# A change to a kernel

A Trainium2 kernel in Tile. Each change is traced through the code before it is run; then its result is given, and at the end why.

## The inputs

From the reference program:

~~~python
kernel_name = 'mk_pixart_resid_d1_seqx_r4_7ef65d'
~~~

The reference program's inputs, by name, type and shape:

~~~text
x: float32 [16, 128, 256]
ctx_1024: float32 [16, 128, 256]
cond_1024: float32 [16, 256]
L0_xcond_ln1_w: float32 [256]
L0_xcond_ln1_b: float32 [256]
L0_xcond_ln2_w: float32 [256]
L0_xcond_ln2_b: float32 [256]
L0_xcond_Wq: float32 [1024, 256]
L0_xcond_Wkv: float32 [2048, 256]
L0_xcond_Wo: float32 [256, 1024]
L0_ffn_router_DE: float32 [256, 8]
L0_ffn_w1_eDF: float32 [8, 256, 704]
L0_ffn_w3_eDF: float32 [8, 256, 704]
L0_ffn_w2_eFD: float32 [8, 704, 256]
L0_ffn_ws1_DF: float32 [256, 704]
L0_ffn_ws3_DF: float32 [256, 704]
L0_ffn_ws2_FD: float32 [704, 256]
~~~

## The kernel

This version passes the check below. Parts that the changes do not touch are left out, as marked.

~~~python
from contextlib import ExitStack
import concourse.bass as bass
import concourse.tile as tile
from concourse import mybir
from concourse.bass import ds, ts
from concourse.masks import make_identity
from concourse._compat import with_exitstack
F32 = mybir.dt.float32
I32 = mybir.dt.int32
AF = mybir.ActivationFunctionType
ALU = mybir.AluOpType
AX = mybir.AxisListType
PSUM = bass.MemoryType.PSUM
Offset = bass.IndirectOffsetOnAxis
P = 128
# ... lines 16 to 37 left out
):
    nc = tc.nc
    B, S, D = x.shape
    INNER = wq_t.shape[1]
    E, F = w1.shape[0], w1.shape[2]
    HD = 64
    H = INNER // HD
    NP = H // 2
    DC = D // P
    NG = B // 2
    FC = F // P
    FR = F - FC * P
# ... lines 50 to 52 left out
    TB = 2 * P
    BL = 32
    NB = P // BL
    NF = FC + 1
# ... lines 57 to 63 left out
    const = ctx.enter_context(tc.tile_pool(name="const", bufs=1))
    keep = ctx.enter_context(tc.tile_pool(name="keep", bufs=1, side="right"))
    mwork = ctx.enter_context(tc.tile_pool(name="mwork", bufs=2, side="right"))
    ps_s = ctx.enter_context(tc.tile_pool(name="ps_s", bufs=2, space=PSUM))
    ps_m = ctx.enter_context(tc.tile_pool(name="ps_m", bufs=3, space=PSUM))
    ps_o = ctx.enter_context(tc.tile_pool(name="ps_o", bufs=1, space=PSUM))
# ... lines 70 to 80 left out
    idle = mwork.tile([P, FC + 1, TB], F32, tag="mid", name="idle")
    nc.vector.memset(idle[:, 0, :], 0.0)
    idle_ps = ps_m.tile([P, TB], F32, tag="mm", name="idle_ps")
# ... lines 84 to 89 left out
    zero = mwork.tile([P, TB], F32, tag="sl", name="zero")
# ... lines 91 to 93 left out
    x_rows = tc.dram_tile([NT, D], F32, name="x_rows")
    h_rows = tc.dram_tile([NT + 1, D], F32, name="h_rows")
    s_rows = tc.dram_tile([NT + 1, D], F32, name="s_rows")
    hT = keep.tile([P, DC, NT], F32, name="hT")
    scores = const.tile([P, B, E], F32, name="scores")
    def newton(pool, v, n, tag):
        half = pool.tile([P, n], F32, tag=tag + "h", name=tag + "h")
        nc.vector.tensor_scalar(half, v, -0.5, None, ALU.mult)
        seed = pool.tile([P, n], I32, tag=tag + "s", name=tag + "s")
        nc.vector.tensor_scalar(seed, v.bitcast(I32), 1, None, ALU.logical_shift_right)
        yi = pool.tile([P, n], I32, tag=tag + "i", name=tag + "i")
        nc.vector.tensor_scalar(yi, seed, -1.0, RSQRT_SEED, ALU.mult, ALU.add)
        y = yi.bitcast(F32)
        for k in range(3):
            a = pool.tile([P, n], F32, tag=tag + "a", name=tag + "a")
            nc.vector.tensor_tensor(a, y, y, ALU.mult)
            nc.vector.tensor_tensor(a, a, half, ALU.mult)
            y1 = pool.tile([P, n], F32, tag=f"{tag}y{k}", name=f"{tag}y{k}")
# ... lines 112 to 119 stand in the diff
        w13 = shared["w13"] = w13.rearrange("p (c f) -> p c f", c=DC)
        a1 = ws1.rearrange("(c p) f -> p c f", p=P)
        a3 = ws3.rearrange("(c p) f -> p c f", p=P)
        nc.gpsimd.dma_start(out=w13[:, :, 0:F], in_=a1)
        nc.gpsimd.dma_start(out=w13[:, :, F : F + FR], in_=a3[:, :, FC * P : F])
        nc.gpsimd.dma_start(out=w13[:, :, F + FR : 2 * F], in_=a3[:, :, 0 : FC * P])
    def load_shared_down():
        wd = shared["wd"] = keep.tile([P, FC + 1, D], F32, name="wsd")
        nc.gpsimd.dma_start(
            out=wd[:, 0:FC, :], in_=ws2[0 : FC * P, :].rearrange("(c p) d -> p c d", p=P)
        )
        nc.gpsimd.memset(wd[0 : P - FR, FC, :], 0.0)
        nc.gpsimd.dma_start(out=wd[P - FR : P, FC, :], in_=ws2[FC * P : F, :])
    def product(t, ps, col):
        for c in range(DC):
            nc.tensor.matmul(
                ps,
                lhsT=shared["w13"][:, c, ds(col, P)],
                rhs=hT[:, c, ts(t, TB)],
# ... lines 139 to 141 left out
    def hidden(t, mid, f):
        sl = mwork.tile([P, TB], F32, tag="sl", name=f"sl_{t}_{f}")
        if f < FC:
            ps = ps_m.tile([P, 2, TB], F32, tag="mm", name=f"p_{t}_{f}")
# ... lines 146 to 148 left out
            nc.vector.tensor_tensor(mid[:, f, :], ps[:, 1, :], sl, ALU.mult)
            return
        ps = ps_m.tile([P, TB], F32, tag="mm", name=f"pr_{t}")
        product(t, ps, FC * P)
        nc.scalar.activation(sl[P - FR : P, :], ps[0:FR, :], AF.Silu)
        nc.vector.tensor_tensor(
            mid[P - FR : P, FC, :], ps[P - FR : P, :], sl[P - FR : P, :], ALU.mult
        )
    def down(t, mid, xr):
        rows = slice(t * TB, (t + 1) * TB)
        py = ps_m.tile([P, 2, D], F32, tag="mm", name=f"ys_{t}")
        for i in range(2):
            for f in range(FC + 1):
                nc.tensor.matmul(
                    py[:, i, :],
                    lhsT=mid[:, f, ts(i, P)],
                    rhs=shared["wd"][:, f, :],
                    start=(f == 0),
                    stop=(f == FC),
                )
        nc.vector.tensor_tensor(xr, py, xr, ALU.add)
        nc.gpsimd.dma_start(out=s_rows[rows, :].rearrange("(b p) d -> p b d", p=P), in_=xr)
    def shared_expert():
        pend = None
        for t in range(NT // TB - 1):
            rows = slice(t * TB, (t + 1) * TB)
            xr = mwork.tile([P, 2, D], F32, tag="xr", name=f"xr_{t}", bufs=3)
            nc.gpsimd.dma_start(out=xr, in_=x_rows[rows, :].rearrange("(b p) d -> p b d", p=P))
            mid = mwork.tile([P, FC + 1, TB], F32, tag="mid", name=f"mid_{t}")
            nc.gpsimd.memset(mid[0 : P - FR, FC, :], 0.0)
            for f in range(FC + 1):
                hidden(t, mid, f)
                yield
            if pend is not None:
                down(*pend)
                yield
            pend = (t, mid, xr)
        yield "last"
# ... lines 187 to 189 left out
    def held(mid):
        t = NT // TB - 1
        xr = mwork.tile([P, 2, D], F32, tag="xr", name=f"xr_{t}", bufs=3)
        nc.gpsimd.memset(mid[0 : P - FR, FC, :], 0.0)
        for f in range(FC + 1):
            hidden(t, mid, f)
            yield
        for i in range(2):
            load = nc.sync.dma_start(out=xr[:, i, :], in_=out[B - 2 + i])
            for s in scattered:
                tc.add_manual_dep(
# ... lines 201 to 203 left out
                    reason="rows of any token may come from any tile",
                )
        for i in range(2):
            py = ps_m.tile([P, D], F32, tag="mm", name=f"ys_{t}_{i}")
            for f in range(FC + 1):
                nc.tensor.matmul(
                    py,
                    lhsT=mid[:, f, ts(i, P)],
                    rhs=shared["wd"][:, f, :],
                    start=(f == 0),
                    stop=(f == FC),
                )
            nc.vector.tensor_tensor(xr[:, i, :], py, xr[:, i, :], ALU.add)
            nc.sync.dma_start(out=out[B - 2 + i], in_=xr[:, i, :])
    def shared_unit():
        return next(stream, None)
    with ExitStack() as at:
        wts = at.enter_context(tc.tile_pool(name="wts", bufs=1))
        work = at.enter_context(tc.tile_pool(name="work", bufs=2))
        small = at.enter_context(tc.tile_pool(name="small", bufs=3))
        xres, tokens = {}, {}
        early = keep.tile([P, DC * 2 * F], F32, tag="late", name="early")
        ctx_rows = early[:, DC * INNER : DC * INNER + 2 * D].rearrange("p (i d) -> p i d", i=2)
        def load_tokens(g):
            b0 = 2 * g
            xres[g] = work.tile([P, 2, D], F32, tag="xres", name=f"xres_{g}", bufs=4)
            nc.sync.dma_start(out=xres[g], in_=x[b0 : b0 + 2].rearrange("b p d -> p b d"))
            tokens[g] = ctx_rows
            nc.sync.dma_start(
                out=tokens[g], in_=lat_ctx[b0 : b0 + 2].rearrange("b p d -> p b d")
            )
        xres[0] = work.tile([P, 2, D], F32, tag="xres", name="xres_0", bufs=4)
# ... lines 236 to 239 left out
        k_sums = wts.tile([P, 3, 2, 256], F32, name="k_sums")
        v_sums = wts.tile([P, 3, 2, 256], F32, name="v_sums")
        wo = wts.tile([P, NP, D], F32, name="wo")
        nc.sync.dma_start(out=xres[0][:, 0, :], in_=x[0])
# ... lines 244 to 254 left out
        nc.sync.dma_start(out=xres[0][:, 1, :], in_=x[1])
# ... lines 256 to 279 left out
        def inputs(g):
            st = {}
            def stats(i):
                if i == 0:
                    st["mv"] = small.tile([P, 4, 2], F32, tag="inmv", name=f"inmv_{g}")
                for k in (2 * i, 2 * i + 1):
                    t = (xres[g] if i == 0 else tokens[g])[:, k % 2, :]
                    s6 = small.tile([P, 6], F32, tag="inst", name=f"inst_{g}_{k}")
                    nc.vector.bn_stats(s6, t)
                    nc.vector.bn_aggr(st["mv"][:, k, :], s6)
            def variances():
                mv = st["mv"]
# ... lines 292 to 296 left out
                st["newton"] = newton(small, v, 4, "j4")
            def iterate(n):
                for _ in range(n):
                    st["r"] = next(st["newton"])
            def scale(i):
                if i == 0:
                    st["z"] = work.tile([P, 2, D], F32, tag="z", name=f"z_{g}", bufs=1)
                for k in (2 * i, 2 * i + 1):
                    t = (xres[g] if i == 0 else tokens[g])[:, k % 2, :]
                    o = (st["z"] if i == 0 else tokens[g])[:, k % 2, :]
                    normed(o, t, (st["mv"][:, k, 0:1], st["r"][:, k : k + 1]))
            def transpose(chunks):
                cs, z = tokens[g], st["z"]
                if chunks[0] == 0:
                    kvTs[g] = work.tile([P, 2 * DC, 2, 2, S], F32, tag="kvT", name=f"kvT_{g}")
                kvT = kvTs[g]
                for c in chunks:
                    pt = ps_m.tile([P, 2, 2, S], F32, tag="mm", name=f"kvt_{g}_{c}")
# ... lines 315 to 335 left out
            return (
                [lambda: stats(0), lambda: stats(1), variances]
                + [lambda: iterate(1)] * 3
                + [lambda: scale(0), lambda: scale(1)],
                transpose,
            )
        def first_inputs(i):
            if i == 0:
                kvTs[0] = work.tile([P, 2 * DC, 2, 2, S], F32, tag="kvT", name="kvT_0")
            pair = (tokens[0][:, i, :], xres[0][:, i, :])
# ... lines 346 to 370 left out
            z = work.tile([P, 2, D], F32, tag="z", name=f"fz_{i}", bufs=1)
            for c in range(DC):
                for k, t in enumerate(pair):
                    normed(z[:, k, ts(c, P)], t[:, ts(c, P)], (mv[:, k, 0:1], r[:, k : k + 1]))
            for c in range(DC):
                pt = [
                    ps_m.tile([P, S], F32, tag="mm", name=f"fkvt_{i}_{c}_0"),
# ... lines 378 to 389 left out
                nc.scalar.activation(
                    kvTs[0][:, c, i, 1, :],
                    pt[1],
                    AF.Identity,
                    bias=mod_b[:, c, i : i + 1],
                    scale=mod_w[:, c, i : i + 1],
                )
        QK = 1.0 / (HD ** 0.5)
        HS = H // 2
# ... lines 399 to 404 left out
        def q_half(g, h):
            qTs[g, h] = half(work, g, h, [P, HC, 2, S], "qT")
# ... lines 407 to 420 left out
        def q_keep(g, j):
            at = 2 * (j % 2)
            nc.scalar.activation(
                qTs[g, j // 2][:, at : at + 2], pqs.pop((g, j)), AF.Copy, scale=QK
            )
        def q_unit(g, j):
            for jj in range(2):
                q_piece(g, j, jj, ps_m, "mm")
# ... lines 429 to 434 left out
        def k_plain(b, h, m):
            g, i = b // 2, b % 2
            if (g, h) not in kTs:
                kTs[g, h] = half(work, g, h, [P, 2, HC, 2 * S], "kT")
            pk = ps_m.tile([P, 2, 2 * S], F32, tag="mm", name=f"pk_{b}_{h}_{m}")
# ... lines 440 to 446 left out
                        stop=(c == DC - 1),
                    )
            nc.scalar.copy(*keys_in_blocks(kTs[g, h][:, i, 2 * m : 2 * m + 2, :], pk))
        def v_plain(b, h, t):
            g, i = b // 2, b % 2
            if (g, h) not in vs:
                vs[g, h] = half(work, g, h, [P, 2, 2, INNER // 2], "v")
            pv = ps_m.tile([P, 512], F32, tag="mm", name=f"pv_{b}_{h}_{t}")
            for c in range(DC):
                nc.tensor.matmul(
                    pv,
                    lhsT=kvTs[g][:, c, i, t, :],
                    rhs=wv[:, c, ts(h, 512)],
                    start=(c == 0),
# ... lines 461 to 475 stand in the diff
            engine.tensor_tensor(blk(2, 1), blk(1, 1), blk(0, 1), ALU.subtract)
            engine.tensor_tensor(blk(2, 0), blk(0, 1), blk(0, 0), ALU.subtract)
            engine.tensor_tensor(blk(3, 0), blk(1, 1), blk(2, 0), ALU.subtract)
            engine.tensor_tensor(blk(3, 1), blk(3, 0), blk(1, 0), ALU.subtract)
        def k_block(h, m, c):
            return wks[2 * h + m][:, c, :]
        def v_block(h, m, c):
            return wv[:, c, ds(h * 512 + m * 256, 256)]
        class Seven:
            def __init__(self, kind, g, h):
                self.kind, self.g, self.h = kind, g, h
                if kind == "k":
                    self.o = kTs[g, h] = half(work, g, h, [P, 2, HC, 2 * S], "kT")
                else:
                    self.o = vs[g, h] = half(work, g, h, [P, 2, 2, INNER // 2], "v")
                self.bank = {}
                block, sums = (k_block, k_sums) if kind == "k" else (v_block, v_sums)
                T = kvTs[g]
                self.pair = {
                    1: (block(h, 0, 0), T[:, 0, 0]),
                    2: (block(h, 0, 1), T[:, 1, 0]),
                    3: (sums[:, 2, h, :], T[:, 1, 1]),
                    4: (block(h, 1, 1), T[:, 3, 1]),
                    5: (sums[:, 0, h, :], T[:, 2, 0]),
                    6: (sums[:, 1, h, :], T[:, 3, 0]),
                    7: (block(h, 1, 0), T[:, 2, 1]),
                }
            def product(self, n, bank, first=True):
                if first and bank not in self.bank:
                    self.bank[bank] = ps_m.tile(
                        [P, 2, 256], F32, tag="mm", name=f"s{self.kind}{bank}_{self.g}_{self.h}"
# ... lines 507 to 531 left out
            def join(self, m, i, bank, op=ALU.add):
                o, b = self.views(m, i, bank)
                if op is ALU.add:
# ... lines 535 to 540 left out
        p_blocks = [
            [
                tc.dram_tile([NB, BL, NB, 2 * (HS // 2) * BL], F32, name=f"p_blocks_{k}_{n}")
# ... lines 544 to 548 left out
        pes, sums, pTs, heads_out, outT = {}, {}, {}, {}, {}
        def logits(u):
            g, i, h = of_step(u)
            pes[u] = work.tile([P, HS, 2 * S], F32, tag="pe", name=f"pe_{u}")
            sums[u] = small.tile([P, HS], F32, tag="sums", name=f"sums_{u}")
            ps = []
            for n in range(2):
                pl = ps_s.tile([P, 2, 2, 2 * S], F32, tag="S", name=f"S_{u}_{n}")
                for j in range(2):
                    k = 2 * n + j
                    for r in range(2):
                        rows = slice(r * HD, (r + 1) * HD)
                        nc.tensor.matmul(
                            pl[:, r, j, :],
                            lhsT=qTs[g, h][rows, k, i, :],
                            rhs=kTs[g, h][rows, i, k, :],
# ... lines 565 to 571 left out
            nc.vector.tensor_reduce(nmx, pl, AX.X, ALU.max, negate=True)
            return nmx
        def exponents(u, n, pl, nmx, which=range(4)):
            for x in which:
                j, r = x // 2, x % 2
                h = 4 * n + x
                nc.scalar.activation(
                    pes[u][:, h, :],
                    pl[:, r, j, :],
                    AF.Exp,
                    bias=nmx[:, r, j : j + 1],
                    accum_out=sums[u][:, h : h + 1],
                )
        def normalise(u, n):
            rs = small.tile([P, 4], F32, tag="rs", name=f"rs_{u}_{n}")
# ... lines 587 to 593 stand in the diff
                nc.vector.transpose(
                    px[:, :, t].rearrange("p j h q -> p h j q"),
                    pes[u][:, ts(n, 4), ts(t, S)].rearrange("p h (j k) -> p h j k", k=BL),
                )
            nc.sync.dma_start(
                out=p_blocks[u % 2][n].rearrange("i k j x -> (i k) (j x)"),
                in_=px.rearrange("p j t h q -> p (j t h q)"),
            )
        def fetch(u):
            pTs[u] = work.tile([P, 2, NB, 2, HS // 2, BL], F32, tag="pT", name=f"pT_{u}")
            for n in range(2):
                nc.sync.dma_start(
                    out=pTs[u][:, n].rearrange("p i t h q -> p i (t h q)"),
                    in_=p_blocks[u % 2][n].rearrange("i k j x -> (k j) i x"),
                )
        def weigh(u):
            g, i, h = of_step(u)
            o = ps_o.tile([P, HC, S], F32, tag="O", name=f"O_{u}")
# ... lines 612 to 622 left out
        def keep_heads(u):
            outT[u] = work.tile([P, HC, S], F32, tag="oT", name=f"oT_{u}", bufs=3)
            nc.scalar.copy(outT[u], heads_out.pop(u))
        def finish_piece(b, n, pool, tag):
            if n == 0:
                pws[b] = pool.tile([P, D], F32, tag=tag, name=f"pw_{b}")
# ... lines 629 to 633 left out
        def finish_add(b):
            xr = xres[b // 2][:, b % 2, :]
            nc.vector.tensor_tensor(xr, pws.pop(b), xr, ALU.add)
        def finish(b):
            for n in range(4):
                finish_piece(b, n, ps_m, "mm")
            finish_add(b)
        def moe_inputs(g):
            b0 = 2 * g
            st = {}
            def stats():
                xr = st["x"] = xres[g]
                rows = slice(b0 * S, (b0 + 2) * S)
                nc.sync.dma_start(
                    out=s_rows[rows, :].rearrange("(b p) d -> p b d", p=P), in_=xr
                )
                mv = small.tile([P, 2, 2], F32, tag="hmv", name=f"hmv_{g}")
                for i in range(2):
                    s6 = small.tile([P, 6], F32, tag="hst", name=f"hst_{g}_{i}")
                    nc.vector.bn_stats(s6, xr[:, i, :])
                    nc.vector.bn_aggr(mv[:, i, :], s6)
                st["mv"] = mv
            def variances():
                v = small.tile([P, 2], F32, tag="hv", name=f"hv_{g}")
                nc.vector.tensor_scalar(v, st["mv"][:, :, 1], EPS, None, ALU.add)
                st["newton"] = newton(small, v, 2, "j2")
            def iterate():
                st["r"] = next(st["newton"])
            def scale():
                st["h"] = work.tile([P, 2, D], F32, tag="z", name=f"h_{g}", bufs=1)
                for i in range(2):
                    normed(st["h"][:, i, :], st["x"][:, i, :], (st["mv"][:, i, 0:1], st["r"][:, i : i + 1]))
                rows = slice(b0 * S, (b0 + 2) * S)
                nc.sync.dma_start(
                    out=h_rows[rows, :].rearrange("(b p) d -> p b d", p=P), in_=st["h"]
                )
                xres.pop(g)
            def transpose():
                h = st["h"]
                ph = ps_m.tile([P, DC, 2, S], F32, tag="mm", name=f"ph_{g}")
# ... lines 674 to 678 left out
            def choose(pool=ps_m, tag="mm"):
# ... lines 680 to 690 left out
            return [stats, variances] + [iterate] * 3 + [scale], transpose, choose
        t_blocks = [
            [tc.dram_tile([4, NB, BL, NB, BL], F32, name=f"t_blocks_{k}_{c}") for c in range(DC)]
            for k in range(2)
        ]
        h_blocks = [
            [tc.dram_tile([2, NB, BL, NB, BL], F32, name=f"h_blocks_{k}_{c}") for c in range(DC)]
            for k in range(2)
        ]
        def norms(gt, gh):
            st = {}
            nt, nh = (4 if gt is not None else 0), (2 if gh is not None else 0)
            def var():
                if "v" not in st:
                    st["v"] = small.tile([P, nt + nh], F32, tag=f"jv{nt + nh}", name=f"jv_{gt}_{gh}")
                return st["v"]
            def t_stats(i):
                if i == 0:
                    st["tmv"] = small.tile([P, 4, 2], F32, tag="inmv", name=f"inmv_{gt}")
                for k in (2 * i, 2 * i + 1):
                    t = (xres[gt] if i == 0 else tokens[gt])[:, k % 2, :]
                    s6 = small.tile([P, 6], F32, tag="inst", name=f"inst_{gt}_{k}")
                    nc.vector.bn_stats(s6, t)
                    nc.vector.bn_aggr(st["tmv"][:, k, :], s6)
            def t_variances():
                v, mv = var(), st["tmv"]
# ... lines 717 to 720 left out
            def h_stats():
                rows = slice(2 * gh * S, (2 * gh + 2) * S)
                xr = xres[gh]
                nc.sync.dma_start(
                    out=x_rows[rows, :].rearrange("(b p) d -> p b d", p=P), in_=xr
                )
                mv = st["hmv"] = small.tile([P, 2, 2], F32, tag="hmv", name=f"hmv_{gh}")
                for i in range(2):
                    s6 = small.tile([P, 6], F32, tag="hst", name=f"hst_{gh}_{i}")
                    nc.vector.bn_stats(s6, xr[:, i, :])
                    nc.vector.bn_aggr(mv[:, i, :], s6)
            def h_variances():
                nc.vector.tensor_scalar(
                    var()[:, nt : nt + 2], st["hmv"][:, :, 1], EPS, None, ALU.add
                )
            def iterate():
                for st["r"] in newton(small, var(), nt + nh, f"j{nt + nh}"):
                    pass
            def t_scale(i):
                if i == 0:
                    st["z"] = work.tile([P, 2, D], F32, tag="z", name=f"z_{gt}", bufs=1)
# ... lines 742 to 760 stand in the diff
                        in_=px[:, c].rearrange("p m j q -> p m (j q)"),
                    )
            def t_fetch():
                kvTs[gt] = work.tile([P, 2 * DC, 2, 2, S], F32, tag="kvT", name=f"kvT_{gt}")
                for c in range(DC):
                    nc.sync.dma_start(
                        out=kvTs[gt][:, c].rearrange("p b t (i q) -> p (b t i) q", q=BL),
                        in_=t_blocks[gt % 2][c].rearrange("m i k j q -> (k j) (m i) q"),
# ... lines 769 to 785 stand in the diff
            def h_turn():
                rows = mwork.tile([P, 2, D], F32, tag="xr", name=f"hx_{gh}", bufs=3)
                px = rows.rearrange("p i d -> p (i d)").rearrange(
                    "p (c m j q) -> p c m j q", c=DC, m=2, j=NB
                )
                for m in range(2):
                    nc.vector.transpose(
                        px[:, :, m],
                        st["h"][:, m, :].rearrange("p (c k j) -> p c j k", c=DC, k=BL),
                    )
                for c in range(DC):
                    nc.sync.dma_start(
                        out=h_blocks[gh % 2][c].rearrange("m i k j q -> (i k) m (j q)"),
                        in_=px[:, c].rearrange("p m j q -> p m (j q)"),
                    )
            def h_fetch():
                cols = ds(2 * gh * S, 2 * S)
                for c in range(DC):
                    nc.sync.dma_start(
                        out=hT[:, c, cols].rearrange("p (m q) -> p m q", q=BL),
                        in_=h_blocks[gh % 2][c].rearrange("m i k j q -> (k j) (m i) q"),
                    )
            return dict(
                t_stats=t_stats, t_variances=t_variances, h_stats=h_stats, h_variances=h_variances,
                iterate=iterate, t_scale=t_scale, t_turn=t_turn, t_fetch=t_fetch, modulate=modulate,
                h_scale=h_scale, h_turn=h_turn, h_fetch=h_fetch,
# ... lines 812 to 814 left out
        def plain_step(u, units, side=(), behind=()):
# ... lines 816 to 829 left out
            normalise(u, 0)
            exponents(u, 1, ps[1], nm)
            unit()
            normalise(u, 1)
            unit()
            for f in side:
                f()
            while len(units) > 1:
                unit()
            turn(u, 0)
            turn(u, 1)
            fetch(u)
            for f in behind:
                f()
# ... lines 844 to 850 stand in the diff
                    f()
            def other(n):
                if n < len(between):
                    between[n]()
                if n in kept:
                    kept[n]()
            ps = logits(u)
# ... lines 858 to 863 stand in the diff
            other(0)
            seven.product(1, "X")
            seven.hold(0, 0, "X")
            exponents(u, 0, ps[0], nm[0], (2, 3))
            aside(0)
            seven.product(5, "Z")
            other(1)
            normalise(u, 0)
            seven.hold(1, 1, "Z")
            seven.product(6, "X", False)
            seven.hold(0, 1, "X")
            exponents(u, 1, ps[1], nm[1])
            aside(1)
            seven.product(2, "Y")
            seven.join(0, 0, "Y")
# ... lines 879 to 891 stand in the diff
            fetch(u)
            aside(3)
            for f in behind:
                f()
            weigh(u - 1)
        def finishing(b):
            return [lambda n=n: finish_piece(b, n, ps_o, "O") for n in range(4)], {3: lambda: finish_add(b)}
        def asking(g, h):
            j = 2 * h
            return (
                [lambda n=n: q_piece(g, j + n // 2, n % 2, ps_o, "O") for n in range(4)],
                {1: lambda: q_keep(g, j), 3: lambda: q_keep(g, j + 1)},
            )
        modulation()
        first_inputs(0)
# ... lines 907 to 916 stand in the diff
            f()
        for j in range(4):
            q_unit(0, j)
        def second_inputs(c):
            transpose([c])
            if c == DC - 1:
                load_tokens(2)
        pairs, choices = {}, {}
        for g in range(NG):
            b0, b1 = 2 * g, 2 * g + 1
            u = 4 * g
            gt, gh = (g + 2 if g + 2 < NG else None), (g - 1 if g else None)
            now = pairs[g] = norms(gt, gh)
# ... lines 930 to 1001 stand in the diff
                )
        choose = [choices.pop(NG - 2)]
        keep_heads(2 * B - 2)
        finish(B - 2)
        for j in range(3):
            shared_unit()
        weigh(2 * B - 1)
        shared_unit()
        keep_heads(2 * B - 1)
        shared_unit()
        finish(B - 1)
        late, h_transpose, last_choose = moe_inputs(NG - 1)
        for i, f in enumerate(late):
            f()
            if i % 2 == 1:
                shared_unit()
        shared_unit()
        h_transpose()
        choose[0]()
        shared_unit()
        last_choose()
    wexp = ctx.enter_context(tc.tile_pool(name="wexp", bufs=1))
    mconst = ctx.enter_context(tc.tile_pool(name="mconst", bufs=1))
    rwork = ctx.enter_context(tc.tile_pool(name="rwork", bufs=3))
    scratch = ExitStack()
    mscratch = scratch.enter_context(tc.tile_pool(name="mscratch", bufs=1))
    w13s = [wexp.tile([P, DC, 2 * F], F32, name=f"w13_{k}") for k in range(3)]
    w2s = [wexp.tile([P, NF, D], F32, name=f"w2_{k}") for k in range(5)]
# ... lines 1030 to 1050 left out
    def slot_table(n, tile_f, row, num, pay, col, there, sent, table, gates, at, name):
# ... lines 1052 to 1066 left out
        pt = ps_o.tile([P, 2, n], F32, tag="O", name=name)
# ... lines 1068 to 1080 left out
        while b < B:
            now, m = there_now, there_now.shape[1]
            if b + m < B:
                there_now = find(b + m)
            for k in range(m):
                nc.tensor.matmul(
                    pt.rearrange("p k j -> p (k j)"),
                    lhsT=now[:, k, :],
# ... lines 1089 to 1097 left out
    def route():
# ... lines 1099 to 1108 left out
        before = mscratch.tile([P, P], F32, name="before")
# ... lines 1110 to 1149 left out
        pc = ps_m.tile([P, 2, B * E], F32, tag="mm", name="counts")
# ... lines 1151 to 1156 left out
        run = prefix(
# ... lines 1158 to 1160 left out
            lambda k, n: mscratch.tile([P, n], F32, tag="run", name=f"run{k}", bufs=2),
# ... lines 1162 to 1178 left out
        nc.vector.tensor_tensor(posf, run, cnt[:, 1, :], ALU.subtract)
# ... lines 1180 to 1188 left out
        def steps(w, length, name, marks):
            o = None
            for k, n, op in marks:
                for _ in range(n // BL):
                    a = mscratch.tile([P, length], F32, name=f"{name}{k}_{op.name}", tag=name, bufs=2)
                    if o is None:
# ... lines 1195 to 1199 left out
        slot = mscratch.tile([P, B], F32, name="slot")
# ... lines 1201 to 1278 left out
    inputs_t = [rwork.tile([P, DC, WMAX], F32, name=f"xT_{k}", bufs=1) for k in range(NREST)]
    x_blocks = tc.dram_tile([DC, 2 * NB, BL, NB, BL], F32, name="x_blocks")
    rests = [[] for _ in range(NTILE - 2 * E)]
    for w in range(NREST):
        at = sum(REST[:w])
        assert at // P == (at + REST[w] - 1) // P
        rests[at // P] += [(w, at % P + i, 2 * P + i) for i in range(0, REST[w], BL)]
    def gather(t, tag="xg"):
        xg = rwork.tile([P, D], F32, tag=tag, name=f"xg_{t}")
# ... lines 1288 to 1298 left out
    def transpose_inputs(t, to):
        xg = xgs.pop(t)
        px = ps_m.tile([P, DC, P], F32, tag="mm", name=f"px_{t}")
        for c in range(DC):
            nc.tensor.transpose(px[:, c, :], xg[:, ts(c, P)], ident)
        nc.vector.tensor_copy(to, px)
    def transpose_pair(pair):
        px = ps_m.tile([P, DC, 2, P], F32, tag="mm", name=f"px_{pair[0]}")
        for i, t in enumerate(pair):
            xg = xgs.pop(t)
            for c in range(DC):
                nc.tensor.transpose(px[:, c, i, :], xg[:, ts(c, P)], ident)
        if pair[0] == 0:
            nc.vector.tensor_copy(
                inputs_t[0][:, :, 0 : 2 * P], px.rearrange("p c i q -> p c (i q)")
            )
            return
        for i, t in enumerate(pair):
            for w, at, to in rests[t - 2 * E]:
                nc.vector.tensor_copy(inputs_t[w][:, :, ds(to, BL)], px[:, :, i, ds(at, BL)])
    def turn_inputs(w):
        for i in range(2):
            t = 2 * w + i
            gate(t)
            px = rwork.tile([P, DC, NB, BL], F32, tag="xp", name=f"xp_{t}")
            nc.vector.transpose(px, xgs.pop(t).rearrange("p (c k j) -> p c j k", c=DC, k=BL))
            nc.sync.dma_start(
                out=x_blocks[:, ts(i, NB)].rearrange("c i k j q -> (i k) c (j q)"),
                in_=px.rearrange("p c j q -> p c (j q)"),
# ... lines 1328 to 1334 left out
    def expert_of(w, engine):
        return engine.value_load(routing["expert"][0:1, w : w + 1], min_val=0, max_val=E - 1)
    def load_up(k, w, engine=nc.sync):
        e = expert_of(w, engine)
        a1, a3 = (a[ds(e, 1)].rearrange("e (c p) f -> p (e c) f", p=P) for a in (w1, w3))
        engine.dma_start(out=w13s[k][:, :, 0:F], in_=a1)
        engine.dma_start(out=w13s[k][:, :, F : F + FR], in_=a3[:, :, FC * P : F])
        engine.dma_start(out=w13s[k][:, :, F + FR : 2 * F], in_=a3[:, :, 0 : FC * P])
    def load_down(k, w, engine=nc.sync):
        e = expert_of(w, engine)
        a2 = w2[ds(e, 1)]
        engine.dma_start(
            out=w2s[k][:, 0:FC, :],
            in_=a2[:, 0 : FC * P, :].rearrange("e (c p) d -> p (e c) d", p=P),
        )
        engine.dma_start(
            out=w2s[k][:, FC, :], in_=a2[:, F - P : F, :].rearrange("e p d -> p (e d)")
        )
    def up(w13, xT, n, mid, f, name):
        if f < FC:
            ps = ps_s.tile([P, 2, 512], F32, tag="S", name=f"u_{name}_{f}")
        else:
            ps = ps_m.tile([P, 1, 512], F32, tag="mm", name=f"ur_{name}")
        sl = mwork.tile([P, WMAX], F32, tag="sl", name=f"rsl_{name}_{f}")[:, 0:n]
        for k, col in enumerate((f * P, F + FR + f * P) if f < FC else (FC * P,)):
# ... lines 1360 to 1367 left out
        if f < FC:
            nc.scalar.activation(sl, ps[:, 0, 0:n], AF.Silu)
            nc.vector.tensor_tensor(mid[:, f, 0:n], ps[:, 1, 0:n], sl, ALU.mult)
        else:
            hi = slice(P - FR, P)
            nc.scalar.activation(sl[hi, :], ps[0:FR, 0, 0:n], AF.Silu)
            nc.vector.tensor_tensor(mid[hi, FC, 0:n], ps[hi, 0, 0:n], sl[hi, :], ALU.mult)
    def stream_rows(t):
        sg = rwork.tile([P, D], F32, tag="sg", name=f"sg_{t}", bufs=6)
# ... lines 1377 to 1385 left out
    def out_rows(t, parts, sg):
        py = ps_m.tile([P, D], F32, tag="mm", name=f"yr_{t}")
        n = max(r.stop for r, _, _ in parts)
        for f in range(NF):
            for rows, mid, wd in parts:
                nc.tensor.matmul(
                    py[rows, :], lhsT=mid[:, f, :], rhs=wd[:, f, :], start=(f == 0), stop=(f == NF - 1)
# ... lines 1393 to 1404 left out
    aside = route()
    while True:
        if next(aside, None) == "chain":
            next(aside, None)
        if shared_unit() == "last":
            break
    for _ in aside:
        pass
    scratch.close()
    hidden_t = ctx.enter_context(tc.tile_pool(name="hidden_t", bufs=1))
    mids = [hidden_t.tile([P, NF, WMAX], F32, name=f"mid_w{k}") for k in range(5)]
    for mid in mids:
        nc.gpsimd.memset(mid[0 : P - FR, FC, :], 0.0)
# ... lines 1418 to 1427 left out
    for w in range(E):
        for f in range(NF):
            up(w13s[w % 3], inputs_t[w % NREST], WINDOWS[w], mids[w % 5], f, f"w{w}")
            if f == 0:
# ... lines 1432 to 1441 left out
                else:
                    shared_unit()
# ... lines 1444 to 1451 left out
    def ending():
        rest = held(mids[E % 5][:, :, 0:TB])
# ... lines 1454 to 1458 left out
    def overflow():
        area = mids[E % 5].rearrange("p f t -> p (f t)")
        used = [0]
        def make(shape, dtype, name):
# ... lines 1463 to 1471 left out
            return o if dtype is F32 else o.bitcast(dtype)
# ... lines 1473 to 1478 left out
        tiles = make([P, E], F32, "tiles")
# ... lines 1480 to 1482 left out
        nc.vector.tensor_tensor(base, upto, tiles, ALU.subtract)
# ... lines 1484 to 1486 left out
        slot = make([P, B], F32, "slot")
# ... lines 1488 to 1513 left out
        kept = {k: routing[k] for k in late}
        routing.update(late)
        mid = mids[E % 5]
        nc.gpsimd.memset(mid[0 : P - FR, FC, :], 0.0)
        for t in range(NOVER):
# ... lines 1519 to 1525 left out
            for f in range(NF):
                up(w13s[0], xT, P, mid, f, f"o{t}")
            out_rows(t, [(slice(0, P), mid[:, :, 0:P], w2s[0])], sg)
        routing.update(kept)
# ... lines 1530 to 1544 left out
def kernel(**inputs):
# ... lines 1546 to 1549 left out
    B, S, D = a["x"].shape
    vecs = np.stack([*a["cond_1024"], *(a[f"L0_xcond_{n}"] for n in ("ln1_w", "ln1_b", "ln2_w", "ln2_b"))])
    feeds = {
        "x": a["x"],
        "lat_ctx": a["ctx_1024"],
        "vecs": vecs.reshape(B + 4, D // P, P).transpose(2, 1, 0),
# ... lines 1556 to 1574 left out
    args["out"] = nc.dram_tensor("out_0_dram", (B, S, D), F32, kind="ExternalOutput").ap()
# ... lines 1576 to 1579 left out
~~~

## The check

Each version is built for the chip and then run in the instruction-level simulator with its race detector on. The run must end, and the outputs must be finite and agree with the reference within bounds. A version can fail by a data race, a semaphore race, a deadlock, NaN or inf, wrong values, a read of memory that it has not written, or a refusal by the build. The simulator fills memory that was never written with NaN and refuses most reads of bytes that still belong to an earlier tile. Tile gives a tile its slot at its first write; tiles of one tag take their slots in the order in which the code first writes them, while other ready work may be reordered; a deadlock over slots is found when the kernel is built.

## Change 1, to the kernel above

~~~diff
--- before.py
+++ after.py
@@ -112,8 +112,8 @@
             nc.vector.scalar_tensor_tensor(y1, a, 1.5, y, ALU.add, ALU.mult)
             y = y1
             yield y
-    def normed(o, i, mr):
-        nc.vector.tensor_scalar(o, i, mr[0], mr[1], ALU.subtract, ALU.mult)
+    def normed(o, i, mr, engine=nc.vector):
+        engine.tensor_scalar(o, i, mr[0], mr[1], ALU.subtract, ALU.mult)
     shared, scattered = {}, []
     def load_shared_up():
         w13 = keep.tile([P, DC * 2 * F], F32, tag="late", name="ws13")
@@ -461,15 +461,14 @@
                     stop=(c == DC - 1),
                 )
             nc.scalar.copy(vs[g, h][:, i, t, :], pv)
-        def weight_sums(block, sums, engine):
-            def op(o, i, j, what):
-                engine.tensor_tensor(o, i, j, what)
-            for h in range(2):
-                s1, s2, s4 = (sums[:, k, h, :] for k in range(3))
-                op(s1, block(h, 1, 0), block(h, 1, 1), ALU.add)
-                op(s2, s1, block(h, 0, 0), ALU.subtract)
-                op(s4, block(h, 0, 1), s2, ALU.subtract)
-                op(block(h, 1, 0), block(h, 0, 0), block(h, 1, 0), ALU.subtract)
+        def weight_sums(block, sums, h, engine):
+            s1, s2, s4 = (sums[:, k, h, :] for k in range(3))
+            engine.tensor_tensor(s1, block(h, 1, 0), block(h, 1, 1), ALU.add)
+            engine.tensor_tensor(s2, s1, block(h, 0, 0), ALU.subtract)
+            engine.tensor_tensor(s4, block(h, 0, 1), s2, ALU.subtract)
+        def weight_difference(block, h, engine):
+            o = block(h, 1, 0)
+            engine.tensor_tensor(o, block(h, 0, 0), o, ALU.subtract)
         def token_sums(g, engine):
             def blk(k, i):
                 return kvTs[g][:, k, i].rearrange("p t s -> p (t s)")
@@ -587,7 +586,7 @@
             nc.vector.reciprocal(rs, sums[u][:, ts(n, 4)])
             for i in range(4):
                 w = pes[u][:, 4 * n + i, :]
-                nc.gpsimd.tensor_scalar(w, w, rs[:, i : i + 1], None, ALU.mult)
+                nc.gpsimd.tensor_scalar(w, w, rs[:, i : i + 1], 1.0, ALU.mult, ALU.mult)
         def turn(u, n):
             px = work.tile([P, NB, 2, HS // 2, BL], F32, tag="px", name=f"px_{u}_{n}")
             for t in range(2):
@@ -742,19 +741,23 @@
                 for k in (2 * i, 2 * i + 1):
                     t = (xres[gt] if i == 0 else tokens[gt])[:, k % 2, :]
                     o = (st["z"] if i == 0 else tokens[gt])[:, k % 2, :]
-                    normed(o, t, (st["tmv"][:, k, 0:1], st["r"][:, k : k + 1]))
-            def t_turn():
-                rows = mwork.tile([P, FC + 1, TB], F32, tag="mid", name=f"tx_{gt}")
-                px = rows.rearrange("p f t -> p (f t)")[:, 0 : 4 * D].rearrange(
-                    "p (c m j q) -> p c m j q", c=DC, m=4, j=NB
-                )
-                for m in range(4):
+                    normed(o, t, (st["tmv"][:, k, 0:1], st["r"][:, k : k + 1]), nc.gpsimd)
+            def t_turn(i):
+                if i == 0:
+                    rows = mwork.tile([P, FC + 1, TB], F32, tag="mid", name=f"tx_{gt}")
+                    st["px"] = rows.rearrange("p f t -> p (f t)")[:, 0 : 4 * D].rearrange(
+                        "p (c m j q) -> p c m j q", c=DC, m=4, j=NB
+                    )
+                px = st["px"]
+                for m in (1 - i, 3 - i):
                     nc.vector.transpose(
                         px[:, :, m],
                         (st["z"] if m % 2 else tokens[gt])[:, m // 2, :].rearrange(
                             "p (c k j) -> p c j k", c=DC, k=BL
                         ),
                     )
+                if i == 0:
+                    return
                 for c in range(DC):
                     nc.sync.dma_start(
                         out=t_blocks[gt % 2][c].rearrange("m i k j q -> (i k) m (j q)"),
@@ -769,17 +772,21 @@
                     )
             def modulate(c):
                 def scaled(o, w, b):
-                    nc.vector.tensor_scalar(o, o, w, b, ALU.mult, ALU.add)
+                    nc.scalar.activation(o, o, AF.Identity, bias=b, scale=w)
                 kvT = kvTs[gt][:, c]
                 scaled(kvT[:, :, 0, :], vec[:, c, C_W1 : C_W1 + 1], vec[:, c, C_B1 : C_B1 + 1])
                 for i in range(2):
                     b = 2 * gt + i
                     scaled(kvT[:, i, 1, :], mod_w[:, c, b : b + 1], mod_b[:, c, b : b + 1])
             def h_scale():
-                h = st["h"] = work.tile([P, 2, D], F32, tag="z", name=f"h_{gh}", bufs=1)
+                if gt is None:
+                    h = work.tile([P, 2, D], F32, tag="z", name=f"h_{gh}", bufs=1)
+                else:
+                    h = mwork.tile([P, 2, D], F32, tag="xr", name=f"h_{gh}", bufs=3)
+                st["h"] = h
                 for i in range(2):
                     r = st["r"][:, nt + i : nt + i + 1]
-                    normed(h[:, i, :], xres[gh][:, i, :], (st["hmv"][:, i, 0:1], r))
+                    normed(h[:, i, :], xres[gh][:, i, :], (st["hmv"][:, i, 0:1], r), nc.gpsimd)
                 rows = slice(2 * gh * S, (2 * gh + 2) * S)
                 nc.sync.dma_start(out=h_rows[rows, :].rearrange("(b p) d -> p b d", p=P), in_=h)
                 xres.pop(gh)
@@ -844,7 +851,7 @@
             unit()
             if u > 0:
                 weigh(u - 1)
-        def seven_step(u, seven, between=(), kept=(), sides=((), (), (), ()), behind=()):
+        def seven_step(u, seven, between=(), kept=(), sides=((), (), (), ()), behind=(), last=(), fore=()):
             between, kept = list(between), dict(kept)
             def aside(n):
                 for f in sides[n]:
@@ -858,6 +865,8 @@
             if u >= 2 * B - 2:
                 recall_exp()
             keep_heads(u - 2)
+            for f in fore:
+                f()
             nm = [maxima(u, 0, ps[0])]
             exponents(u, 0, ps[0], nm[0], (0, 1))
             nm.append(maxima(u, 1, ps[1]))
@@ -879,13 +888,15 @@
             other(2)
             seven.product(7, "X", False)
             seven.hold(1, 0, "X")
+            aside(2)
             normalise(u, 1)
-            aside(2)
             turn(u, 0)
             seven.join_held()
             other(3)
             seven.product(4, "Y")
             seven.join(1, 0, "Y", ALU.subtract)
+            for f in last:
+                f()
             seven.product(3, "Z", False)
             seven.join(0, 1, "Z")
             turn(u, 1)
@@ -907,10 +918,13 @@
         for h in range(2):
             for m in range(2):
                 k_plain(0, h, m)
+        weight_sums(v_block, v_sums, 1, nc.gpsimd)
+        weight_difference(v_block, 1, nc.gpsimd)
         first_inputs(1)
         tokens.pop(0)
         load_tokens(1)
         later_loads()
+        weight_sums(v_block, v_sums, 0, nc.gpsimd)
         pieces, transpose = inputs(1)
         v_plain(0, 0, 0)
         for f in pieces:
@@ -930,72 +944,86 @@
             had = pairs.pop(g - 1, None)
             if gh is not None:
                 choices[gh] = moe_inputs(gh)[2]
-            def stats():
-                return (
-                    [lambda: now["t_stats"](0), lambda: now["t_stats"](1), now["t_variances"]]
-                    if gt is not None
-                    else []
-                )
-            def roots():
-                h = [now["h_stats"], now["h_variances"]] if gh is not None else []
-                return h + ([now["iterate"]] if gt is not None or gh is not None else [])
-            def scales():
-                if gt is None:
-                    return [], []
-                return (
-                    [lambda: now["t_scale"](0), lambda: now["t_scale"](1)],
-                    [now["t_turn"]],
-                )
+            def on(*names):
+                return [
+                    (lambda name=n: now[name]()) if isinstance(n, str) else (lambda n=n: now[n[0]](n[1]))
+                    for n in names
+                ]
+            t_on = on if gt is not None else (lambda *names: [])
+            h_on = on if gh is not None else (lambda *names: [])
+            roots = on("iterate") if gt is not None or gh is not None else []
+            turns = (t_on(("t_turn", 0)), t_on(("t_turn", 1)), (), ())
+            scaled = t_on(("t_scale", 0), ("t_scale", 1))
             if g == 0:
-                turns = [lambda c=c: second_inputs(c) for c in range(DC)]
+                turn_c = [lambda c=c: second_inputs(c) for c in range(DC)]
                 ks = [lambda m=m: k_plain(1, 0, m) for m in range(2)]
                 plain_step(
                     0,
-                    [ks[0], turns[0], ks[1], turns[1]]
+                    [ks[0], turn_c[0], ks[1], turn_c[1]]
                     + [lambda: v_plain(0, 0, 1), lambda: v_plain(1, 0, 0), lambda: v_plain(1, 0, 1)],
                 )
                 load_shared_down()
+                weight_sums(k_block, k_sums, 0, nc.gpsimd)
+                token_sums(0, nc.gpsimd)
                 plain_step(
                     1,
                     [lambda m=m: k_plain(1, 1, m) for m in range(2)]
                     + [lambda: q_unit(1, 0)],
-                    [lambda: weight_sums(v_block, v_sums, nc.vector), lambda: token_sums(0, nc.gpsimd)],
+                    t_on(("t_stats", 0), ("t_stats", 1), "t_variances"),
                 )
                 ask, kept = asking(1, 0)
                 seven_step(
                     2, Seven("v", 0, 1), ask[2:], {1: kept[3]},
-                    (stats(), (), (), [lambda: weight_sums(k_block, k_sums, nc.vector)]),
-                    [lambda: token_sums(1, nc.gpsimd)],
-                )
-                a, b = scales()
+                    (
+                        (), roots, (),
+                        [lambda: token_sums(1, nc.gpsimd), lambda: weight_difference(k_block, 0, nc.gpsimd)]
+                        + scaled,
+                    ),
+                )
                 ask, kept = asking(1, 1)
-                seven_step(3, Seven("k", 1, 0), ask, kept, (roots(), a, (), b))
+                seven_step(
+                    3, Seven("k", 1, 0), ask, kept, turns,
+                    on("t_fetch")
+                    + [
+                        lambda: weight_difference(v_block, 0, nc.gpsimd),
+                        lambda: weight_sums(k_block, k_sums, 1, nc.gpsimd),
+                        lambda: weight_difference(k_block, 1, nc.gpsimd),
+                    ],
+                )
                 continue
             had_t, had_h = g + 1 < NG, g > 1
             if g + 1 == NG:
                 load_shared_up()
-            s0 = [had["h_scale"], had["h_turn"]] if had_h else []
-            loads = [lambda: load_tokens(g + 2)] if gt is not None else []
-            loads += [had["t_fetch"]] if had_t else []
+            fore = [lambda: load_tokens(g + 2)] if gt is not None else []
             ask, kept = finishing(b0 - 2)
-            seven_step(u, Seven("v", g, 0), ask, kept, (s0[:1], s0[1:], (), ()), loads)
+            seven_step(
+                u, Seven("v", g, 0), ask, kept,
+                ([had["h_turn"]] if had_h else (), (), (), ()),
+                [had["h_fetch"]] if had_h else [],
+                fore=fore,
+            )
             ask, kept = finishing(b0 - 1)
             mod = [lambda: had["modulate"](0), lambda: had["modulate"](1)] if had_t else []
-            late_loads = [had["h_fetch"]] if had_h else []
-            late_loads += [lambda: token_sums(g + 1, nc.gpsimd)] if had_t else []
-            seven_step(u + 1, Seven("k", g, 1), ask, kept, (stats(), mod, (), ()), late_loads)
+            mod += [lambda: token_sums(g + 1, nc.gpsimd)] if had_t else []
+            seven_step(
+                u + 1, Seven("k", g, 1), ask, kept,
+                (t_on(("t_stats", 0)), t_on(("t_stats", 1), "t_variances"), (), mod),
+            )
+            choice = [lambda: choices.pop(g - 2)(ps_m, "mm")] if g - 2 in choices else []
             if g + 1 < NG:
-                a, b = scales()
                 ask, kept = asking(g + 1, 0)
-                if g - 2 in choices:
-                    choices.pop(g - 2)(ps_o, "O")
-                seven_step(u + 2, Seven("v", g, 1), ask, kept, ((), (), (), roots()))
+                seven_step(
+                    u + 2, Seven("v", g, 1), ask, kept,
+                    (h_on("h_stats", "h_variances"), roots, (), ()), scaled, choice,
+                )
                 ask, kept = asking(g + 1, 1)
-                seven_step(u + 3, Seven("k", g + 1, 0), ask, kept, (a, b, (), ()))
+                seven_step(
+                    u + 3, Seven("k", g + 1, 0), ask, kept, turns, t_on("t_fetch") + h_on("h_scale")
+                )
             else:
-                choices.pop(g - 2)(ps_o, "O")
                 seven_step(
-                    u + 2, Seven("v", g, 1), (), {}, ((), (), (), roots()), [shared_unit] * 2
+                    u + 2, Seven("v", g, 1), (), {}, (h_on("h_stats", "h_variances"), roots, (), ()),
+                    [shared_unit] * 2, choice,
                 )
                 plain_step(
                     u + 3, [shared_unit] * 6, [], [now["h_scale"], now["h_turn"], now["h_fetch"]]
~~~

### Trace

1. Hunks in order.
 - `normed` gains an `engine` argument.
 - `weight_sums` takes one `h` and loses its last subtraction, which moves to `weight_difference` (wks, wv, k_sums, v_sums).
 - `normalise` gets a second scalar, the immediate 1.0.
 - `t_scale` runs on GpSimd. `t_turn(i)` is split in two (tag "mid").
 - `modulate` runs on ScalarE. `h_scale` runs on GpSimd, in tag "xr" or "z".
 - `seven_step` gains `last` and `fore`, and `aside(2)` moves ahead of `normalise(u, 1)`.
 - The prologue calls the V sums early.
 - The group loop places stats, roots, scales, turns, fetches, loads and choices in other steps.

2. Is any in-place weight difference made before a reader of the old weight?
 - `weight_difference(v_block, 1, ...)` writes wv[:, 0, 768:1024]. Every printed `v_plain` call has h=0 and reads `wv[:, c, ts(h, 512)]`, columns 0..511. These are disjoint.
 - `weight_difference(v_block, 0, ...)` writes wv[:, 0, 256:512] behind step 3. The last `v_plain` with h=0 is in step 0.
 - For K, h=0, the write goes to wks[1][:, 0, :] in side 3 of step 2. `k_plain(1, 0, m)` ran in step 0.
 - For K, h=1, the write is behind step 3. `k_plain(1, 1, m)` ran in step 1.
 - No reader of an old weight is left behind any of them.

3. Are the sums taken before the difference, and before their use?
 - s1 needs the original block(h,1,0).
 - V1: sums, then difference, on adjacent lines. V0: sums in the prologue, difference behind step 3. K0: sums after step 0, difference in step 2. K1: both behind step 3, in the right order.
 - Users are Seven("v",0,1) at step 2, Seven("k",1,0) at step 3, Seven("v",1,0) at step 4 and Seven("k",1,1) at step 5. Each finds its sums and difference written earlier in code order.
 - In step 2, side 3 stands after that step's products and touches only K weights and kvT_1.

4. Is wv loaded before the first `weight_sums(v_block, v_sums, 1, nc.gpsimd)`? That call now stands before `later_loads()`. The body of `later_loads` and the loads among lines 236 to 279 are left out, so the line that fills wv cannot be seen. The old first reader, `v_plain(0, 0, 0)`, stood after `later_loads()`. This stays open; a load placed there would make the new call read unwritten memory.

5. Token sums. `token_sums(0)` moves to before step 1, when kvT_0 is complete from both `first_inputs` calls. It writes chunks 2 and 3 only, while k_plain and v_plain read c < DC = 2. `token_sums(1)` in step 2 follows the transposes of step 0. For g ≥ 1 it follows both `modulate` calls in the same list. The order is correct.

6. kvT slots (bufs=2). kvT_{g+2} now has its first write in `t_fetch` behind step u+3 of group g and takes the slot of kvT_g.
 - The last reader of kvT_g is Seven("v", g, 1) in step u+2. Step u+3 reads kvT_{g+1}. The slot is free without a cycle.
 - For g=0, kvT_2 waits on step 2's products.
 - `modulate` for kvT_{g+1} comes in step u+1 of the next group, before `asking(g+1, 0)` in u+2 reads it.

7. xres (bufs=4) and ctx_rows (one buffer).
 - `fore` loads xres_{g+2} at step u. Live then are g-1, g and g+1. xres[g-2] had its last use in `h_scale` behind the previous group's u+3, so a fourth slot is available.
 - tokens[g+2] overwrites ctx_rows, whose reader `t_turn(1)` was in the previous group's last step. For g=1, tokens[3] follows turn(1) of gt=2 in step 3.
 - At g=NG-1 there is no load, so ws13 on tag "late" waits only on finished readers.

8. Statistics chain.
 - g=0: t_stats run in step 1 (tokens[2] loaded in step 0), iterate in step 2 side 1, scale in side 3, turns in step 3, then fetch.
 - g ≥ 1: t_stats and t_variances run in u+1. h_stats and h_variances run in u+2 side 0, followed by one iterate over nt+nh columns in side 1.
 - All columns of `var()` are written before newton reads them. At g=NG-2 and NG-1 nt is 0 and only the h columns exist.
 - xres[g-1] is final before h_stats: its second `finish_add` is kept 3 of step u+1.

9. `t_turn`. Call 0 allocates "mid" and writes m = 1 and 3 from z. Call 1 writes m = 0 and 2 from tokens, then issues the stores. All four m are written before a DMA reads px. The view is kept in `st["px"]` and no other "mid" tile stands between the calls.

10. `h_scale` buffers. For gt not None, h sits in "xr" (three slots), written behind u+3, read by `h_turn` in side 0 of the next step, which allocates hx in "xr". Two are live of three. The shape [P, 2, D] matches the tag. For gt None it uses "z", whose earlier user z_{NG-1} or h is turned before it. The row DMA is tracked too.

11. `choice` now opens an "mm" tile inside a Seven step. ps_m has three slots, held by X, Z and Y. Could a fourth hang?
 - At `last`, X has had `seven.hold(1, 0, "X")`, Y has had `seven.join(1, 0, "Y", ALU.subtract)`, and `join_held()` has run. Only Z awaits product 3.
 - X frees from work that precedes the request, so no cycle arises.
 - `choose` ran before with ps_o, which has one slot, so its slot demand is modest.
 - Z's partial sum lies in another bank, and the Trainium skill's PSUM page limits a first-matmul bit clear to its own 2 KiB bank, so Z's accumulation survives.
 - hT for g-2 was fetched behind step u.

12. Operand legality. GpSimd `normed` has SBUF operands and two fp32 [P,1] scalars. `normalise` multiplies by 1.0, which changes nothing. `nc.scalar.activation(o, o, AF.Identity, bias=b, scale=w)` computes w·o+b, as the Trainium skill's ScalarE page gives func(scale·in + bias). Identity with pointer scale and bias already stands in `first_inputs`. Identity is a cheap function, and the page's filler examples suggest no costly set switch.

13. Closures and arguments. `on` binds names by default arguments. `now`, `had` and `g` are bound late, but each list is run within its own iteration. In step u+2 the positional order gives `scaled` to behind and `choice` to last. `aside(2)` moved with every sides[2] empty. `choices.pop(g - 2)` runs from g=2, after choices[g-2] was set in group g-1.

14. Weighing. Slots, values and order close in the printed code. The riskiest new access in view is the "mm" tile of `choice`, closed by X's earlier `seven.hold(1, 0, "X")`. The unseen load of wv is the remaining doubt, and a miss there would be a read of unwritten memory. A pass is expected.

Verdict before the run: it passes the check (chance of passing: 77 in 100).

### Result

The version passed the check. It also gave the right result on a Trainium2 chip.

## Why change 1 passed

A near version deadlocked:

~~~text
DeadlockException: Deadlock detected!
Tile hx_6_4249 (needed by I-4250, InstStreamTranspose from kernel.py::795) is waiting for a slot of tag 'xr' of pool 'mwork' (bufs=3); all of that tag's slots are held by h_6_4245, xr_0_4116, xr_1_4222.
Tile p_1_3_4302 (needed by I-4303, InstMatmult from kernel.py::135) is waiting for a slot of tag 'mm' of pool 'ps_m' (bufs=3); all of that tag's slots are held by p_1_1_4257, p_1_2_4294, pw_14_4283.
If the tiles on a line above must be live at the same time, raise bufs= for their tag or give some of them another tag.
  line 1600, in kernel: with tile.TileContext(nc) as tc:
~~~

From that version to this one:

~~~diff
--- before.py
+++ after.py
@@ -780,5 +780,9 @@
                     scaled(kvT[:, i, 1, :], mod_w[:, c, b : b + 1], mod_b[:, c, b : b + 1])
             def h_scale():
-                h = st["h"] = mwork.tile([P, 2, D], F32, tag="xr", name=f"h_{gh}", bufs=3)
+                if gt is None:
+                    h = work.tile([P, 2, D], F32, tag="z", name=f"h_{gh}", bufs=1)
+                else:
+                    h = mwork.tile([P, 2, D], F32, tag="xr", name=f"h_{gh}", bufs=3)
+                st["h"] = h
                 for i in range(2):
                     r = st["r"][:, nt + i : nt + i + 1]
~~~

The place most likely to break is the "xr" tag (`bufs=3`) in the last group. The final `plain_step` runs five of its `[shared_unit] * 6` and then `had`-free `now["h_scale"], now["h_turn"], now["h_fetch"]`. By then seven shared units have run, counting the two behind the previous step; the last unit of `plain_step` stands after `behind`. They have opened xr_0 and xr_1, as the message shows. Both wait for `down`, which `shared_expert` issues for a tile only after the next tile's hidden pieces, so later in code.

The passing version takes h from `work`, tag "z", under `if gt is None:`. Then "xr" holds xr_0, xr_1 and hx_6: three of three.

The near version always took h from "xr". Its slots are h_6, xr_0 and xr_1. h_6 frees only after the transposes of `h_turn`, which need hx_6, a fourth slot. xr_0 needs the later `down`. This is the message's first line, and h_6, which it names as a holder, is the tile whose tag the diff changes.

The second line is likely the consequence: p_1_1 and pw_14 wait for Vector work queued behind the blocked transpose, so p_1_3 gets no "mm" slot and `down` is not reached.

For other groups `gt` is set or no shared unit has run yet, so h and hx fit. The rule, slots held by live tiles, comes from the message.

The trace in hindsight. One statement is false: step 3 says that side 3 of step 2 "touches only K weights and kvT_1", but that list ends in `+ scaled`, whose `t_scale` calls also write z and tokens[2]. They touch no weights or sums, so the order that step 3 argues still holds. The forecast rested on steps 6 to 11, the slot and order checks. Step 10 came closest: it notes "For gt None it uses "z"", but counts "Two are live of three" only for the other branch. It never sets hx beside xr_0 and xr_1 in the last group, where the count is three of three. Step 14 therefore names the "mm" tile of `choice` as the riskiest access, while the near run broke on "xr". Step 4 rested on left-out lines: whether wv is loaded before the first `weight_sums`. The simulator pass settles that for the simulator, and the separate chip run gave the right result. Step 11 leans partly on the unprinted body of `choose`; the pass shows no deadlock there.

To carry over. When a change moves a tile to another tag, count that tag's live tiles at every call site, including a last group where pipelined work already holds slots until code that comes later.
